# A change to a kernel

A Trainium2 kernel in raw Bass. Each change is traced through the code before it is run; then its result is given, and at the end why.

## The inputs

From the reference program:

~~~python
kernel_name = 'mk_adj_ffn_d1_adj_256_5d840a'
~~~

The reference program's inputs, by name, type and shape:

~~~text
x: float32 [4096, 256]
adj: int32 [4096, 4096]
L0_gnn_W: float32 [4, 256, 64]
L0_gnn_a: float32 [4, 128, 1]
L0_ffn_ln1_w: float32 [256]
L0_ffn_ln2_w: float32 [256]
L0_ffn_wq: float32 [256, 256]
L0_ffn_wk: float32 [128, 256]
L0_ffn_wv: float32 [128, 256]
L0_ffn_wo: float32 [256, 256]
L0_ffn_router_w: float32 [8, 256]
L0_ffn_w1: float32 [8, 682, 256]
L0_ffn_w2: float32 [8, 256, 682]
L0_ffn_w3: float32 [8, 682, 256]
~~~

## The kernel

This version passes the check below. Parts that the changes do not touch are left out, as marked.

~~~python
from contextlib import ExitStack
import numpy as np
import concourse.bass as bass
from concourse import mybir
P = 128
N = 4096
C = 256
KC = C // P
NT = N // P
CH = 512
NC = N // CH
TPC = CH // P
H = 4
D = C // H
# ... lines 15 to 20 left out
E = 8
# ... lines 22 to 24 left out
UPW = MF * 2 * P + 64 + MR
MT = MF + 1
EW = KC * UPW + MT * C
TOK = 256
TT = TOK // P
RW = C + E + 1
NS = N // TOK
SLOTS = 2 * N // TOK + E - 1
RANK = slice(0, E)
# ... lines 34 to 38 left out
EXPERT = slice(REGION.stop, REGION.stop + E)
PAD = slice(EXPERT.stop, EXPERT.stop + TT)
PLAN_COLS = PAD.stop
# ... lines 42 to 44 left out
AX = mybir.AxisListType
F32 = mybir.dt.float32
BF16 = mybir.dt.bfloat16
U32 = mybir.dt.uint32
# ... lines 49 to 52 left out
    def sb(self, name, shape, dt=F32):
        return self.ctx.enter_context(self.nc.sbuf_tensor(name, shape, dt))
# ... lines 55 to 57 left out
    def sem(self, name):
        if not self.sems:
            self.ctx.callback(self.clear)
        self.sems.append(self.nc.alloc_semaphore(name=name))
        return self.sems[-1]
# ... lines 63 to 67 left out
        self.eng, self.sem, self.n = eng, sem, 0
    def step(self, ins):
        self.n += 1
        ins.then_inc(self.sem, 1)
        self.eng.wait_ge(self.sem, self.n)
def spread(ap, axis, count):
    ap = ap.unsqueeze(axis)
    shape = list(ap.shape)
    shape[axis] = count
    return ap.to_broadcast(shape)
def inverse_root(chain, v, root, y, t, roots_out, n, done=None):
    chain.eng.wait_ge(roots_out, n)
    chain.step(chain.eng.reciprocal(y, root))
    chain.step(chain.eng.tensor_tensor(t, y, y, ALU.mult))
    chain.step(chain.eng.tensor_tensor(t, t, v, ALU.mult))
    chain.step(chain.eng.tensor_scalar(t, t, -0.5, 1.5, ALU.mult, ALU.add))
    last = chain.eng.tensor_tensor(y, y, t, ALU.mult)
    if done is None:
        chain.step(last)
    else:
        last.then_inc(done, 1)
def graph_prepare(nc, io, keep):
# ... lines 90 to 93 left out
    GROUPS = ((0, 1), (1, 3), (3, 5), (5, 7), (7, 8))
    GROUP_AFTER = {0: 1, 2: 2, 4: 3, 6: 4}
    with ExitStack() as ctx:
# ... lines 97 to 105 left out
        rows = shared[:, 7 * NT * H:8 * NT * H]
        a_t = m.sb("gp_a", [D, 2 * H])
        ident = m.sb("gp_ident", [P, P])
# ... lines 109 to 111 left out
        var = m.sb("gp_var", [P, NT])
        tmp = m.sb("gp_tmp", [P, NT])
        root = m.sb("gp_root", [P, NT])
# ... lines 115 to 125 left out
        loaded = m.sem("gp_loaded")
# ... lines 127 to 131 left out
        set_up = m.sem("gp_set_up")
        stats_done = m.sem("gp_stats_done")
        var_done = m.sem("gp_var_done")
        root_done = m.sem("gp_root_done")
# ... lines 136 to 143 left out
        rows_kept = m.sem("gp_rows_kept")
# ... lines 145 to 149 left out
        exps_done = m.sem("gp_exps_done")
# ... lines 151 to 155 left out
        stored = m.sem("gp_stored")
# ... lines 157 to 228 left out
        def _(act):
            def roots(g):
                of = slice(GROUPS[g][0] * TPC, GROUPS[g][1] * TPC)
                act.wait_ge(var_done, g + 1)
                act.activation(root[:, of], var[:, of], ACT.Sqrt).then_inc(root_done, 1)
# ... lines 234 to 338 left out
def layer_norm_tail(chain, st, mu, var, tmp, var_done, raw_var=None):
# ... lines 340 to 350 left out
def graph_attention(nc, io, keep):
    QUAD = 4
# ... lines 353 to 358 left out
    QP = QH // PIECES
# ... lines 360 to 366 left out
    with ExitStack() as ctx:
# ... lines 368 to 380 left out
        rows_in = [m.sem(f"ga_rows_in{h}") for h in range(H)]
# ... lines 382 to 389 left out
        stored = m.sem("ga_stored")
# ... lines 391 to 453 left out
        def _(dve):
# ... lines 455 to 495 left out
            def edges(quad):
                at = quad % QP * QUAD
# ... lines 498 to 541 left out
        last = pe.matmul(out, ll, rh, start=False, stop=stop and k == n - 1, skip_group_check=shared)
    return last
def project_qkv(nc, io, keep):
    with ExitStack() as ctx:
# ... lines 546 to 552 left out
        ident = m.sb("pq_ident", [P, P])
# ... lines 554 to 556 left out
        var = m.sb("pq_var", [P, NT])
        tmp = m.sb("pq_tmp", [P, NT])
        root = m.sb("pq_root", [P, NT])
# ... lines 560 to 563 left out
        hn = m.sb("pq_hn", [P, TPC, C])
# ... lines 565 to 574 left out
        loaded = m.sem("pq_loaded")
# ... lines 576 to 582 left out
        root_done = m.sem("pq_root_done")
        y_done = m.sem("pq_y_done")
        scales_done = m.sem("pq_scales_done")
        ms_done = m.sem("pq_ms_done")
        root2_done = m.sem("pq_root2_done")
        hn_done = m.sem("pq_hn_done")
# ... lines 589 to 602 left out
        stored = m.sem("pq_stored")
# ... lines 604 to 606 left out
        GROUPS = ((0, TPC), (TPC, NT))
# ... lines 608 to 615 left out
        def _(sp):
            def load_trig(c, b):
                sp.dma_start(trig[b][:], io["trig"][:, :, bass.ds(c * CH, CH)]).then_inc(trig_in[b], 16)
            def chunk(c, b, pair, last):
# ... lines 620 to 623 left out
                at = bass.ds(c * CH, CH)
# ... lines 625 to 654 left out
        def _(act):
            def high_part(c, b):
                act.wait_ge(turned, c + 1)
                for k in range(KC):
                    act.activation(hh[b][:, k, :], ps_t[k][:], ACT.Copy, scale=ln1[:, k:k + 1]).then_inc(hh_done, 1)
# ... lines 660 to 667 left out
            def roots(g):
                of = slice(*GROUPS[g])
                act.wait_ge(var_done, g + 1)
                act.activation(root[:, of], var[:, of], ACT.Sqrt).then_inc(root_done, 1)
                act.wait_ge(ms_done, g + 1)
                act.activation(root[:, of], mean_square[:, of], ACT.Sqrt).then_inc(root2_done, 1)
                act.wait_ge(scales_done, g + 1)
# ... lines 675 to 729 left out
        def _(dve):
            chain = Chain(dve, dve_steps)
            def low_part(c, b):
                for k in range(KC):
                    dve.wait_ge(hh_done, c * KC + (k + 1))
                    dve.scalar_tensor_tensor(hl[b][:, k, :], ps_t[k][:], ln1[:, k:k + 1], hh[b][:, k, :].bitcast(F32), ALU.mult,
                                             ALU.subtract).then_inc(hl_done, 1)
            def chunk(c, b, pair, last):
                dve.wait_ge(trig_in[b], pair * 16 + 16)
                dve.wait_ge(moved[b], pair * (16 * MOVES))
                for j in range(3):
# ... lines 741 to 751 left out
                    dve.tensor_tensor(rl[b][:, j, :], ta[:, j, :], rh[b][:, j, :].bitcast(F32), ALU.subtract).then_inc(rl_done, 1)
                dve.wait_ge(vh_done, c + 1)
                vt = va[:, bass.ds(c * TPC, TPC), :, :].rearrange("p t g d -> p (t g) d")
                dve.tensor_tensor(vt[:, :, DA:DA + D], ps_v[:].rearrange("p (t g d) -> p (t g) d", g=KV, d=D),
                                  vt[:, :, 0:D].bitcast(F32), ALU.subtract).then_inc(vl_done, 1)
# ... lines 757 to 761 left out
            def scales(g):
# ... lines 763 to 769 left out
                dve.tensor_scalar(mean_square[:, of], mean_square[:, of], 1e-6, None, ALU.add).then_inc(ms_done, 1)
# ... lines 771 to 774 left out
            dve.wait_ge(loaded, 16 * LOADS)
            dve.wait_ge(wh_done, 1)
            dve.tensor_tensor(wl[:], raw[:], wh[:].bitcast(F32), ALU.subtract).then_inc(wl_done, 1)
# ... lines 778 to 784 left out
def sequence_attention(nc, io, keep):
    QB = 6
    SCORES_AHEAD = 2
# ... lines 788 to 793 stand in the diff
    R = len(ROUNDS)
    first = [(n, it, kc, CH if kc < c else (it + 1) * P) for n, (_, c, _) in enumerate(ROUNDS) for it in range(TPC) for kc in range(c + 1)]
    second = [(n, kt, max(0, kt - c * TPC) * P) for n, (_, c, _) in enumerate(ROUNDS) for kt in range((c + 1) * TPC)]
# ... lines 797 to 799 left out
    def first_plan():
        due = [max(0, begin[n] - MAXIMA_AHEAD) if n != 2 else begin[n] - SPREAD_AHEAD - 1 for n in range(R)]
        now, left, plan = begin[2], 0.0, []
# ... lines 803 to 809 left out
    plan = first_plan()
    assert plan[-1].stop == T
    closes = {begin[n + 1] - 1: n for n in range(R)}
    with ExitStack() as ctx:
        m = Pool(nc, ctx)
        identb = m.sb("sa_identb", [P, P], BF16)
        ident = m.sb("sa_ident", [P, P])
# ... lines 817 to 861 left out
        stored = [m.sem(f"sa_stored{b}") for b in range(2)]
        block = ctx.enter_context(nc.Block())
        @block.sync
        def _(sp):
            def load_kv(g, w):
                rows = slice(g * D, (g + 1) * D)
                tiles = slice(PIECES_KV[w][0] * TPC, PIECES_KV[w][1] * TPC)
                at = slice(tiles.start * P, tiles.stop * P)
                done = kv_in[g][w]
                sp.dma_start(ks[g][0:D, at].bitcast(F32), io["k_high"][rows, at]).then_inc(done, 16)
                sp.dma_start(ks[g][D:P, at].bitcast(F32), io["k_low"][rows, at]).then_inc(done, 16)
                sp.dma_start(kb[g][0:D, at].bitcast(F32), io["k_high"][rows, at]).then_inc(done, 16)
                sp.dma_start(va[g][:, tiles].bitcast(F32), io["va"][g, :, tiles, :]).then_inc(done, 16)
            def load_q(n):
                g, c, b = ROUNDS[n]
                head, at = slice((2 * g + b) * D, (2 * g + b + 1) * D), slice(c * CH, (c + 1) * CH)
                sp.dma_start(qa[n % QB][0:D, :].bitcast(F32), io["q_high"][head, at]).then_inc(q_in[n % QB], 16)
                sp.dma_start(qa[n % QB][D:P, :].bitcast(F32), io["q_high"][head, at]).then_inc(q_in[n % QB], 16)
                sp.dma_start(qb[n % QB][0:D, :].bitcast(F32), io["q_low"][head, at]).then_inc(q_in[n % QB], 16)
            load_q(0)
            load_kv(0, 0)
            sp.dma_start(ident[:], io["ident"]).then_inc(const_in, 16)
# ... lines 884 to 890 left out
            for n, (g, c, b) in enumerate(ROUNDS):
# ... lines 892 to 896 left out
                sp.dma_start(io["ya"][c * CH:(c + 1) * CH, col:col + D].rearrange("(t p) d -> p t d", p=P), yo[n % 2][:]).then_inc(stored[n % 2], 16)
# ... lines 898 to 900 left out
                if n in BLANKED_AT:
                    if n == BLANKED_AT.start:
# ... lines 903 to 908 stand in the diff
        @block.gpsimd
        def _(pool):
            pool.memset(onesf[:], 1.0).then_inc(ones_set, 1)
            for tile, name in ((identb, "ident"), (late_k, "late_k"), (late_q, "late_q")):
                pool.dma_start(tile[:], io[name]).then_inc(cast_in, 16)
            pool.wait_ge(const_in, 16)
            def diagonals(n):
# ... lines 916 to 918 left out
                for it in range(TPC):
                    pool.tensor_scalar(dg[n % 2][:, it, :], ident[:], m4[n % 2][:, it:it + 1], -1.0, ALU.mult, ALU.mult).then_inc(diag_done, 1)
# ... lines 921 to 1008 left out
        def _(act):
# ... lines 1010 to 1021 left out
            def keep_sums(n):
# ... lines 1023 to 1025 left out
                act.activation(ysb[:], ps_y[0:DA, :], ACT.Copy).then_inc(y_kept, 1)
            keep_shift(0)
            for t in range(T):
                n, kt, lo = second[t]
                act.wait_ge(full_scored, t + 1)
                act.activation(ps_s[t % 3][:, lo:CH], ps_s[t % 3][:, lo:CH], ACT.Exp, scale=D ** -0.5).then_inc(exp_done, 1)
# ... lines 1032 to 1038 left out
                act.activation(ph[t % 3][:, lo:CH], ps_s[t % 3][:, lo:CH], ACT.Copy).then_inc(ph_done, 1)
            keep_sums(R - 1)
        @block.vector
        def _(dve):
            def maximum(f):
                n, it, kc, cols = first[f]
                dve.wait_ge(scored[f % 2], f // 2 + 1)
                dve.tensor_reduce(mx[n % 2][:, it, kc:kc + 1], ps_n[f % 2][:, 0:cols], AX.X, ALU.max).then_inc(part_max[f % 2], 1)
                if f in closes:
# ... lines 1048 to 1051 left out
                    dve.tensor_reduce(m4[n % 2][:], mx[n % 2][:, :, 0:ROUNDS[n][1] + 1], AX.X, ALU.max).then_inc(max_done, 1)
            def finish(n):
                dve.wait_ge(y_turned, n + 1)
                px = ps_x[:, 0:TPC * DA].rearrange("p (t d) -> p t d", d=DA)
                dve.reciprocal(rec[:].unsqueeze(2), px[:, :, D:DA]).then_inc(rec_done, 1)
                dve.wait_ge(rec_done, n + 1)
                if n >= 2:
                    dve.wait_ge(stored[n % 2], 16 * (n // 2))
                dve.tensor_tensor(yo[n % 2][:], px[:, :, 0:D], spread(rec[:], 2, D), ALU.mult).then_inc(y_done, 1)
# ... lines 1061 to 1063 left out
            for t in range(T):
                n, kt, lo = second[t]
                dve.wait_ge(ph_done, t + 1)
                dve.tensor_tensor(pl[t % 3][:, lo:CH], ps_s[t % 3][:, lo:CH], ph[t % 3][:, lo:CH].bitcast(F32),
                                  ALU.subtract).then_inc(pl_done, 1)
                for f in plan[t]:
                    maximum(f)
                if n > 0 and t == begin[n] + 2:
# ... lines 1072 to 1101 stand in the diff
        h2l = m.sb("jr_h2l", [P, KC, CH], F32R)
        hn = m.sb("jr_hn", [P, NT, RW])
# ... lines 1104 to 1116 stand in the diff
        both = m.sb("jr_both", [P, 2, MOST, E])
        chosen = m.sb("jr_chosen", [P, NT, E], BF16)
        sofar = m.sb("jr_sofar", [P, E])
        added = m.sb("jr_added", [P, E])
        sofar_b = [m.sb(f"jr_sofar_b{g}", [P, E], BF16) for g in range(G)]
        old = m.sb("jr_old", [P, MOST, E])
        place = m.sb("jr_place", [P, 2, MOST])
# ... lines 1124 to 1131 left out
        owner = m.sb("jr_owner", [P, SLOTS])
        base = m.sb("jr_base", [P, SLOTS])
        room = m.sb("jr_room", [P, SLOTS])
        valid = m.sb("jr_valid", [P, TT, SLOTS])
        ps_a = m.bank("jr_ps_a", F32, 2)
        ps_h = m.bank("jr_ps_h", F32, 2)
# ... lines 1138 to 1148 stand in the diff
        ah_done = m.sem("jr_ah_done")
        al_done = m.sem("jr_al_done")
# ... lines 1151 to 1155 left out
        h2l_done = m.sem("jr_h2l_done")
        scored = m.sem("jr_scored")
# ... lines 1158 to 1165 stand in the diff
        shifted = m.sem("jr_shifted")
        exps_done = m.sem("jr_exps_done")
        chosen_done = m.sem("jr_chosen_done")
        weights_done = m.sem("jr_weights_done")
# ... lines 1170 to 1176 left out
        expert_low = m.sem("jr_expert_low")
        block = ctx.enter_context(nc.Block())
# ... lines 1179 to 1194 stand in the diff
            for c in range(3, NC):
                sp.wait_ge(ya_turned, c - 2)
                load(c)
            sp.wait_ge(pads_stored, 32)
        @block.gpsimd
        def _(pool):
# ... lines 1201 to 1207 stand in the diff
                pool.wait_ge(places_done, g + 1)
                pool.wait_ge(hn_done, g + 1)
                pool.wait_ge(weights_done, g + 1)
                for i in range(size(g)):
                    for r in range(2):
                        pool.indirect_dma_start(io["sorted_rows"], bass.IndirectOffsetOnAxis(place_at[:, g, r, i:i + 1], 0),
                                                hn[:, group_tiles(g).start + i, :], None).then_inc(scattered, 16)
            for g in range(G):
                if g == G - 1:
                    pool.wait_ge(owners_done, 1)
                    for b in range(2):
# ... lines 1219 to 1224 stand in the diff
        def _(pe):
            def turn_ya(c):
                pe.wait_ge(ya_in[c % 3], 16 * (c // 3 + 1))
# ... lines 1228 to 1243 left out
            def turn_y(c):
                pe.wait_ge(y2_done, c + 1)
                if c > 0:
# ... lines 1247 to 1253 stand in the diff
                pe.wait_ge(h2l_done, KC * (c + 1))
                if c > 0:
                    pe.wait_ge(lg_kept, c)
# ... lines 1257 to 1263 left out
            def rank(g):
                n, first = size(g), group_tiles(g).start
                pe.wait_ge(chosen_done, g + 1)
                if g > 0:
                    pe.wait_ge(places_done, g)
                out = ps_r[:, 0:n * E].rearrange("p (t e) -> p t e", e=E)
                last = pe.matmul(out, before[:], chosen[:, first:first + n, :], start=True, stop=False)
                for i in range(n - 1):
                    last = pe.matmul(out[:, i + 1:n, :], ones[:], spread(chosen[:, first + i, :], 1, n - 1 - i), start=False,
                                     stop=g == 0 and i == n - 2)
                if g > 0:
                    last = pe.matmul(out, ones[:], spread(sofar_b[g - 1][:], 1, n), start=False, stop=True)
                last.then_inc(ranked, 1)
            pe.wait_ge(loaded, 16 * LOADS)
# ... lines 1278 to 1280 left out
            for c in range(NC + 1):
# ... lines 1282 to 1287 left out
                if c < NC:
# ... lines 1289 to 1291 left out
                if c == 0:
                    pe.wait_ge(cast_in, 16)
# ... lines 1294 to 1301 stand in the diff
        def _(act):
            act.wait_ge(loaded, 16 * LOADS)
            act.activation(woh[:], wo[:], ACT.Copy).then_inc(high_done, 1)
            act.activation(wrh[:], wr[:], ACT.Copy).then_inc(high_done, 1)
            def high_part(c):
                act.wait_ge(ya_turned, c + 1)
                if c >= 2:
                    act.wait_ge(joined, c - 1)
                act.activation(ah[c % 2][:].rearrange("p k n -> p (k n)"), ps_a[:], ACT.Copy).then_inc(ah_done, 1)
            def keep_scores(c):
# ... lines 1312 to 1314 left out
                act.activation(lt[:], ps_l[0:E, :], ACT.Copy).then_inc(lt_kept, 1)
            def squares(c):
                act.wait_ge(y2_done, c + 1)
                if c > 0:
# ... lines 1319 to 1325 stand in the diff
                if c > 0:
# ... lines 1327 to 1335 stand in the diff
            def rows(g):
# ... lines 1337 to 1358 stand in the diff
        def _(dve):
            chain = Chain(dve, steps)
            chain.step(dve.memset(sofar[:], 0.0))
            dve.wait_ge(high_done, 2)
            dve.tensor_tensor(wol[:], wo[:], woh[:].bitcast(F32), ALU.subtract).then_inc(low_done, 1)
            dve.tensor_tensor(wrl[:], wr[:], wrh[:].bitcast(F32), ALU.subtract).then_inc(low_done, 1)
            def low_part(c):
                dve.wait_ge(ah_done, c + 1)
                dve.tensor_tensor(al[c % 2][:].rearrange("p k n -> p (k n)"), ps_a[:], ah[c % 2][:].rearrange("p k n -> p (k n)").bitcast(F32),
# ... lines 1368 to 1374 stand in the diff
                    dve.wait_ge(h2h_done, KC * c + (k + 1))
                    dve.scalar_tensor_tensor(h2l[:, k, :], ps_h[:, k * CH:(k + 1) * CH], ln2[:, k:k + 1], h2h[:, k, :].bitcast(F32),
                                             ALU.mult, ALU.subtract).then_inc(h2l_done, 1)
# ... lines 1378 to 1416 stand in the diff
            def put(g):
                n = size(g)
                dve.wait_ge(ranked, g + 1)
                chain.step(dve.tensor_tensor(old[:, 0:n], ps_r[:, 0:n * E].rearrange("p (t e) -> p t e", e=E),
                                             spread(plan[:, REGION], 1, n), ALU.add))
                chain.step(dve.tensor_tensor(both[:, :, 0:n], picks[:, :, 0:n], spread(old[:, 0:n], 1, 2), ALU.mult))
                chain.step(dve.tensor_reduce(place[:, :, 0:n], both[:, :, 0:n], AX.X, ALU.add))
                dve.tensor_copy(place_at[:, g, :, 0:n], place[:, :, 0:n]).then_inc(places_done, 1)
# ... lines 1425 to 1443 stand in the diff
            chain.step(dve.tensor_tensor(over[:], spread(count[:], 2, NS), spread(plan[:, EDGES], 1, E), ALU.is_gt))
            chain.step(dve.tensor_reduce(slots[:], over[:], AX.X, ALU.add))
            chain.step(dve.tensor_tensor(sums[:], spread(slots[:], 1, E), plan[:, UPTO].rearrange("p (a b) -> p a b", b=E), ALU.mult))
            chain.step(dve.tensor_reduce(end[:], sums[:], AX.X, ALU.add))
            chain.step(dve.tensor_tensor(ended[:], spread(end[:], 1, SLOTS), spread(plan[:, SLOT], 2, E), ALU.is_le))
            chain.step(dve.tensor_reduce(owner[:], ended[:], AX.X, ALU.add))
# ... lines 1450 to 1455 left out
            chain.step(dve.scalar_tensor_tensor(begun[:], begun[:], -float(TOK), plan[:, REGION], ALU.mult, ALU.add))
            chain.step(dve.tensor_tensor(ended[:], keep.own[:], spread(begun[:], 1, SLOTS), ALU.mult))
            chain.step(dve.tensor_reduce(base[:], ended[:], AX.X, ALU.add))
            chain.step(dve.tensor_tensor(ended[:], keep.own[:], spread(count[:], 1, SLOTS), ALU.mult))
            chain.step(dve.tensor_reduce(room[:], ended[:], AX.X, ALU.add))
            chain.step(dve.scalar_tensor_tensor(base[:], plan[:, SLOT], float(TOK), base[:], ALU.mult, ALU.add))
            chain.step(dve.scalar_tensor_tensor(room[:], plan[:, SLOT], -float(TOK), room[:], ALU.mult, ALU.add))
            chain.step(dve.tensor_tensor(valid[:], spread(room[:], 1, TT), spread(plan[:, PAD], 2, SLOTS), ALU.is_gt))
            chain.step(dve.scalar_tensor_tensor(valid[:], spread(base[:], 1, TT), -float(E * N), valid[:], ALU.add, ALU.mult))
# ... lines 1465 to 1470 stand in the diff
def experts(nc, io, keep):
    UNITS = MT // 2
    STEPS = SLOTS * UNITS
    PER_SLOT = 2 * UNITS
    RB = 4
    with ExitStack() as ctx:
# ... lines 1477 to 1483 stand in the diff
        xl = [m.sb(f"ex_xl{b}", [P, KC, TOK], F32R) for b in range(2)]
        silu = [m.sb(f"ex_silu{b}", [P, 2, TOK]) for b in range(2)]
# ... lines 1486 to 1488 left out
        out = [m.sb(f"ex_out{b}", [P, TT, C]) for b in range(2)]
        ps_g = [m.bank(f"ex_ps_g{b}") for b in range(2)]
        ps_u = [m.bank(f"ex_ps_u{b}") for b in range(2)]
        ps_o = m.bank("ex_ps_o")
# ... lines 1493 to 1499 stand in the diff
        turned = m.sem("ex_turned")
        xh_done = m.sem("ex_xh_done")
# ... lines 1502 to 1528 left out
        def _(sp):
            sp.dma_start(ident[:], io["ident"]).then_inc(loaded, 16)
# ... lines 1531 to 1540 stand in the diff
                pool.wait_ge(moved, 16 * TT * s)
                pool.wait_ge(out_done, TT * (s + 1))
# ... lines 1543 to 1550 stand in the diff
                pool.dma_start(io["out"][c * CH:(c + 1) * CH, :].rearrange("(t p) f -> p t f", p=P), keep.y[:, c * TPC:(c + 1) * TPC, :],
                               accum_op=ALU.add).then_inc(y_added, 16)
            for s in range(SLOTS):
                if s + 2 < SLOTS:
# ... lines 1555 to 1559 left out
                    if s + 2 >= RB:
# ... lines 1561 to 1567 stand in the diff
            pool.wait_ge(moved, 16 * TT * SLOTS)
        @block.tensor
        def _(pe):
            def turn(s):
                pe.wait_ge(rows_in[s % RB], 16 * TT * (s // RB + 1))
# ... lines 1573 to 1578 left out
            def up(u):
# ... lines 1580 to 1587 left out
                for half in range(2):
                    mt = 2 * j + half
                    at = slice(half * TOK, (half + 1) * TOK)
# ... lines 1591 to 1597 left out
            def down(u):
# ... lines 1599 to 1601 left out
                if s > 0:
                    pe.wait_ge(low_split, (s - 1) * PER_SLOT + 2 * j + 2)
                    if j == 0:
                        pe.wait_ge(out_done, TT * s)
                for half in range(2):
                    mt = 2 * j + half
                    n, at = tall(mt), KC * UPW + mt * C
# ... lines 1609 to 1614 left out
            pe.wait_ge(loaded, 32)
# ... lines 1616 to 1626 left out
        def _(act):
# ... lines 1628 to 1639 left out
            def high_part(u):
                act.wait_ge(prod_done, u + 1)
                if u >= 3:
                    act.wait_ge(down_done, u - 2)
                act.activation(ph[u % 3][:], prod[u % 2][:], ACT.Copy).then_inc(ph_done, 1)
# ... lines 1645 to 1652 left out
            def keep_out(s):
# ... lines 1654 to 1657 left out
                for it in range(TT):
                    act.activation(out[s % 2][:, it, :], ps_o[:, it * C:(it + 1) * C], ACT.Copy,
                                   scale=share[s % 3][:, it:it + 1]).then_inc(out_done, 1)
# ... lines 1661 to 1679 left out
        def _(dve):
# ... lines 1681 to 1701 left out
            def low_part(u):
                dve.wait_ge(ph_done, u + 1)
                dve.tensor_tensor(pl[u % 3][:], prod[u % 2][:], ph[u % 3][:].bitcast(F32), ALU.subtract).then_inc(pl_done, 1)
            def split_weights(s, j):
                b = s % 2
                for n, of in enumerate((up_weights, down_weights)):
                    dve.wait_ge(high_split, (s - 1) * PER_SLOT + 2 * j + n + 1)
                    dve.tensor_tensor(of(keep.wl[b], j), of(keep.raw[b], j), of(keep.wh[b], j).bitcast(F32), ALU.subtract).then_inc(low_split, 1)
# ... lines 1710 to 1731 left out
def build(nc, io):
    scratch(nc, io)
    keep = Keep()
    with ExitStack() as ctx:
        g = Pool(nc, ctx)
        keep.s = g.sb("s", [P, NT, 2, H])
        keep.ef = g.sb("ef", [P, NT, H, 2])
        keep.mean = g.sb("mean_wh", [P, C])
        keep.ge = g.sb("ge", [P, NT * H, GW], BF16)
        keep.gf = g.sb("gf", [P, NT * H, GW], BF16)
        keep.edge = [g.sb(f"edge{b}", [P, NT // 4, CH], BF16) for b in range(5)]
        keep.adj_in = [g.sem(f"adj_in{b}") for b in range(6)]
        graph_prepare(nc, io, keep)
        graph_attention(nc, io, keep)
    keep = Keep()
    with ExitStack() as ctx:
# ... lines 1748 to 1753 stand in the diff
        keep.owner_row = g.sb("owner_row", [P, SLOTS], U32)
# ... lines 1755 to 1760 stand in the diff
        experts(nc, io, keep)
def lay_out(inputs):
# ... lines 1763 to 1774 left out
    for t in range(MF):
        rows = slice(t * P, (t + 1) * P)
# ... lines 1777 to 1793 left out
    plan = np.zeros((P, PLAN_COLS), np.float32)
# ... lines 1795 to 1828 left out
    io = {name: nc.dram_tensor(name, a.shape, mybir.dt.from_np(a.dtype), kind="ExternalInput").ap() for name, a in arrays.items()}
# ... lines 1830 to 1832 left out
~~~

## The check

Each version is built for the chip and then run in the instruction-level simulator with its race detector on. The run must end, and the outputs must be finite and agree with the reference within bounds. A version can fail by a data race, a semaphore race, a deadlock, NaN or inf, wrong values, a read of memory that it has not written, or a refusal by the build. The simulator fills memory that was never written with NaN and refuses most reads of bytes that still belong to an earlier tile. The race detector takes semaphore waits and drains, with what follows from them, as order. Queue order serves between TensorE's matmuls and transposes, except in the row-tile case below; on another engine it does not order a compute instruction's write after an earlier compute instruction's read, whatever the distance. It also counts as data races, when nothing orders them, two engines on one PSUM bank and 32-partition quadrant, reads included; two matmuls from different row tiles of one tiling mode into one bank and quadrant; and two Pool instructions in which different Q7 cores both read or both write the same 16 partitions, the cores being counted from each operand's start partition. A wait on an engine's compute instruction covers its earlier compute instructions. Most reads of SBUF or PSUM bytes last written under another tensor's name are refused, padding included.

## Change 1, to the kernel above

~~~diff
--- before.py
+++ after.py
@@ -788,6 +788,7 @@
     SPREAD_AHEAD = 5
     MAXIMA_AHEAD = 9
     BLANKED_AT = range(8, 24)
+    PREFETCHED_AT = 26
     BLANK = E * N // len(BLANKED_AT)
     PIECES_KV = ((0, 1), (1, 2), (2, 4), (4, 8))
     ROUNDS = [(0, c, b) for c in range(NC) for b in range(2)] + [(1, c, b) for c in reversed(range(NC)) for b in range(2)]
@@ -903,6 +904,15 @@
                         sp.wait_ge(zeros_set, 1)
                     at = (n - BLANKED_AT.start) * BLANK
                     sp.dma_start(io["sorted_rows"][at:at + BLANK, :].rearrange("(p r) f -> p (r f)", p=P), zeros[:]).then_inc(blanked, 16)
+                if n == PREFETCHED_AT:
+                    for tile, name in ((keep.ident, "ident"), (keep.wr, "w_r"), (keep.wo, "w_o"), (keep.ln2, "ln2"), (keep.plan, "plan")):
+                        src = io[name].rearrange("(k p) o -> p k o", p=P) if name in ("w_r", "w_o") else io[name]
+                        sp.dma_start(tile[:], src).then_inc(keep.loaded, 16)
+                    for i in range(3):
+                        c = NC - 1 - i
+                        for b in range(2):
+                            sp.wait_ge(stored[b], 16 * (ROUNDS.index((1, c, b)) // 2 + 1))
+                        sp.dma_start(keep.ya[i][:], io["ya"][c * CH:(c + 1) * CH, :].rearrange("(t p) f -> p t f", p=P)).then_inc(keep.ya_in[i], 16)
             for b in range(2):
                 sp.wait_ge(stored[b], 8 * R)
             sp.wait_ge(blanked, 16 * len(BLANKED_AT))
@@ -1072,30 +1082,28 @@
                     finish(n - 1)
             finish(R - 1)
 def join_and_route(nc, io, keep):
-    GROUPS = ((0,), (1, 2), (3, 4, 5), (6, 7))
+    GROUPS = ((0,), (1, 2), (3, 4), (5, 6), (7,))
     G = len(GROUPS)
     closes = {chunks[-1]: g for g, chunks in enumerate(GROUPS)}
     def group_tiles(g):
         return slice(GROUPS[g][0] * TPC, (GROUPS[g][-1] + 1) * TPC)
     def size(g):
         return len(GROUPS[g]) * TPC
+    def chunk_at(i):
+        return NC - 1 - i
     MOST = max(size(g) for g in range(G))
     with ExitStack() as ctx:
         m = Pool(nc, ctx)
         y = keep.y
-        ident = m.sb("jr_ident", [P, P])
-        wo = m.sb("jr_wo", [P, KC, C])
+        ident, wo, wr, ln2, plan, ya, ya_in, loaded = (keep.ident, keep.wo, keep.wr, keep.ln2, keep.plan, keep.ya, keep.ya_in,
+                                                       keep.loaded)
         woh = m.sb("jr_woh", [P, KC, C], F32R)
         wol = m.sb("jr_wol", [P, KC, C], F32R)
-        wr = m.sb("jr_wr", [P, KC, E])
         wrh = m.sb("jr_wrh", [P, KC, E], F32R)
         wrl = m.sb("jr_wrl", [P, KC, E], F32R)
-        ln2 = m.sb("jr_ln2", [P, KC])
-        plan = m.sb("jr_plan", [P, PLAN_COLS])
         before = m.sb("jr_before", [P, P], BF16)
         ones = m.sb("jr_ones", [P, P], BF16)
         pads = m.sb("jr_pads", [P, TT, RW])
-        ya = [m.sb(f"jr_ya{b}", [P, TPC, C]) for b in range(3)]
         ah = [m.sb(f"jr_ah{b}", [P, KC, CH], F32R) for b in range(2)]
         al = [m.sb(f"jr_al{b}", [P, KC, CH], F32R) for b in range(2)]
         h2h = m.sb("jr_h2h", [P, KC, CH], F32R)
@@ -1104,13 +1112,14 @@
         junk = m.sb("jr_junk", [P, TPC, C])
         sq = m.sb("jr_sq", [P, NT])
         var = m.sb("jr_var", [P, NT])
-        root = m.sb("jr_root", [P, NT])
         r2 = m.sb("jr_r2", [P, NT])
         tmp = m.sb("jr_tmp", [P, NT])
         lt = m.sb("jr_lt", [E, CH])
         lg = m.sb("jr_lg", [P, NT, E])
         w8 = m.sb("jr_w8", [P, MOST, E])
         one = m.sb("jr_one", [P, MOST])
+        most = m.sb("jr_most", [P, MOST])
+        total = m.sb("jr_total", [P, MOST])
         top = m.sb("jr_top", [P, MOST])
         pick = m.sb("jr_pick", [P, MOST, E])
         picks = m.sb("jr_picks", [P, 2, MOST, E])
@@ -1138,11 +1147,9 @@
         ps_y = m.bank("jr_ps_y", F32, 2)
         ps_l = m.bank("jr_ps_l")
         ps_r = m.bank("jr_ps_r")
-        loaded = m.sem("jr_loaded")
         cast_in = m.sem("jr_cast_in")
         set_up = m.sem("jr_set_up")
         pads_stored = m.sem("jr_pads_stored")
-        ya_in = [m.sem(f"jr_ya_in{b}") for b in range(3)]
         high_done = m.sem("jr_high_done")
         low_done = m.sem("jr_low_done")
         ya_turned = m.sem("jr_ya_turned")
@@ -1158,8 +1165,6 @@
         lt_kept = m.sem("jr_lt_kept")
         lt_turned = m.sem("jr_lt_turned")
         lg_kept = m.sem("jr_lg_kept")
-        ms_done = m.sem("jr_ms_done")
-        root_done = m.sem("jr_root_done")
         r2_done = m.sem("jr_r2_done")
         hn_done = m.sem("jr_hn_done")
         steps = m.sem("jr_steps")
@@ -1179,16 +1184,9 @@
         LOADS = 5
         @block.sync
         def _(sp):
-            def load(c):
-                sp.dma_start(ya[c % 3][:], io["ya"][c * CH:(c + 1) * CH, :].rearrange("(t p) f -> p t f", p=P)).then_inc(ya_in[c % 3], 16)
-            load(0)
-            sp.dma_start(ident[:], io["ident"]).then_inc(loaded, 16)
-            sp.dma_start(wo[:], io["w_o"].rearrange("(k p) o -> p k o", p=P)).then_inc(loaded, 16)
-            sp.dma_start(wr[:], io["w_r"].rearrange("(k p) o -> p k o", p=P)).then_inc(loaded, 16)
-            sp.dma_start(ln2[:], io["ln2"]).then_inc(loaded, 16)
-            sp.dma_start(plan[:], io["plan"]).then_inc(loaded, 16)
-            for c in range(1, 3):
-                load(c)
+            def load(i):
+                at = slice(chunk_at(i) * CH, (chunk_at(i) + 1) * CH)
+                sp.dma_start(ya[i % 3][:], io["ya"][at, :].rearrange("(t p) f -> p t f", p=P)).then_inc(ya_in[i % 3], 16)
             sp.wait_ge(set_up, 4)
             sp.dma_start(io["sorted_rows"][E * N:E * N + TT * P, :].rearrange("(t p) f -> p t f", p=P), pads[:]).then_inc(pads_stored, 16)
             sp.dma_start(io["out"][N:N + TT * P, :].rearrange("(t p) f -> p t f", p=P), pads[:, :, 0:C]).then_inc(pads_stored, 16)
@@ -1201,7 +1199,7 @@
             pool.dma_start(before[:], io["before"]).then_inc(cast_in, 16)
             pool.memset(ones[:], 1.0).then_inc(set_up, 1)
             pool.memset(pads[:], 0.0).then_inc(set_up, 1)
-            pool.iota(hn[:, :, C + E:RW].bitcast(U32), [[P, NT]], base=0, channel_multiplier=1).then_inc(set_up, 1)
+            pool.iota(hn[:, :, C + E:RW].bitcast(U32), [[-CH, NC], [P, TPC]], base=(NC - 1) * CH, channel_multiplier=1).then_inc(set_up, 1)
             pool.wait_ge(set_up, 3)
             pool.iota(pads[:, :, C + E:RW].bitcast(U32), [[P, TT]], base=N, channel_multiplier=1).then_inc(set_up, 1)
             def scatter(g):
@@ -1219,6 +1217,9 @@
                         gather_expert(pool, io, keep, b).then_inc(expert_in[b], 16)
                 scatter(g)
             pool.wait_ge(scattered, 16 * 2 * NT)
+            for s in range(2):
+                for t in range(TT):
+                    gather_rows(pool, io, keep, keep.rows[s], s, t).then_inc(keep.rows_in[s], 16)
             for b in range(2):
                 pool.wait_ge(expert_in[b], 16)
         @block.tensor
@@ -1247,7 +1248,7 @@
                     pe.wait_ge(h2l_done, KC * c)
                 for k in range(KC):
                     for it in range(TPC):
-                        last = pe.transpose(ps_h[:, k * CH + it * P:k * CH + (it + 1) * P], y[:, c * TPC + it, k * P:(k + 1) * P], ident[:])
+                        last = pe.transpose(ps_h[:, k * CH + it * P:k * CH + (it + 1) * P], y[:, chunk_at(c) * TPC + it, k * P:(k + 1) * P], ident[:])
                 last.then_inc(y_turned, 1)
             def score(c):
                 pe.wait_ge(h2h_done, KC * (c + 1))
@@ -1294,8 +1295,7 @@
                     pe.wait_ge(set_up, 3)
                 if c - 2 in closes:
                     rank(closes[c - 2])
-            for c in range(NC - 1, NC):
-                rank(closes[c])
+            rank(G - 1)
             pe.wait_ge(places_done, G)
             pe.matmul(ps_r[:, 0:E], ones[:], sofar_b[G - 1][:], start=True, stop=True).then_inc(counted, 1)
         @block.scalar
@@ -1319,7 +1319,7 @@
                     act.wait_ge(sq_done, c)
                 for it in range(TPC):
                     t = c * TPC + it
-                    last = act.activation(junk[:, it, :], y[:, t, :], ACT.Square, accum_out=sq[:, t:t + 1])
+                    last = act.activation(junk[:, it, :], y[:, chunk_at(c) * TPC + it, :], ACT.Square, accum_out=sq[:, t:t + 1])
                 last.then_inc(sq_done, 1)
             def high_rows(c):
                 act.wait_ge(y_turned, c + 1)
@@ -1327,9 +1327,6 @@
                     act.wait_ge(scored, c)
                 for k in range(KC):
                     act.activation(h2h[:, k, :], ps_h[:, k * CH:(k + 1) * CH], ACT.Copy, scale=ln2[:, k:k + 1]).then_inc(h2h_done, 1)
-            def roots(g):
-                act.wait_ge(ms_done, g + 1)
-                act.activation(root[:, group_tiles(g)], var[:, group_tiles(g)], ACT.Sqrt).then_inc(root_done, 1)
             def exps(g):
                 act.wait_ge(shifted, g + 1)
                 act.activation(lg[:, group_tiles(g), :], lg[:, group_tiles(g), :], ACT.Exp).then_inc(exps_done, 1)
@@ -1337,22 +1334,24 @@
                 act.wait_ge(r2_done, g + 1)
                 act.wait_ge(set_up, 3)
                 for t in range(group_tiles(g).start, group_tiles(g).stop):
-                    last = act.activation(hn[:, t, 0:C], y[:, t, :], ACT.Copy, scale=r2[:, t:t + 1])
+                    last = act.activation(hn[:, t, 0:C], y[:, chunk_at(t // TPC) * TPC + t % TPC, :], ACT.Copy, scale=r2[:, t:t + 1])
                 last.then_inc(hn_done, 1)
             high_part(0)
             for c in range(NC + 1):
-                if c - 1 in closes:
-                    roots(closes[c - 1])
                 if c + 1 < NC:
                     high_part(c + 1)
+                if c - 2 in closes:
+                    rows(closes[c - 2])
                 if c >= 1:
                     keep_scores(c - 1)
                 if c < NC:
                     high_rows(c)
+                if c - 2 in closes:
+                    exps(closes[c - 2])
+                if c < NC:
                     squares(c)
-                if c - 1 in closes:
-                    exps(closes[c - 1])
-                    rows(closes[c - 1])
+            rows(G - 1)
+            exps(G - 1)
             act.wait_ge(expert_in[0], 16)
             act.activation(keep.wh[0][:], keep.raw[0][:], ACT.Copy).then_inc(expert_high, 1)
         @block.vector
@@ -1368,7 +1367,7 @@
                                   ALU.subtract).then_inc(al_done, 1)
             def add(c):
                 dve.wait_ge(joined, c + 1)
-                yt = y[:, c * TPC:(c + 1) * TPC, :]
+                yt = y[:, chunk_at(c) * TPC:(chunk_at(c) + 1) * TPC, :]
                 dve.tensor_tensor(yt, yt, ps_y[:].rearrange("p (t f) -> p t f", f=C), ALU.add).then_inc(y2_done, 1)
             def low_rows(c):
                 for k in range(KC):
@@ -1378,39 +1377,45 @@
             def keep_scores(c):
                 dve.wait_ge(lt_turned, c + 1)
                 dve.tensor_copy(lg[:, c * TPC:(c + 1) * TPC, :], ps_l[:, 0:TPC * E].rearrange("p (t e) -> p t e", e=E)).then_inc(lg_kept, 1)
-            def mean_squares(g):
+            def best(g, weights, out):
+                n, rank = size(g), spread(plan[:, RANK], 1, size(g))
+                chain.step(dve.tensor_tensor(pick[:, 0:n], weights, spread(most[:, 0:n], 2, E), ALU.is_equal))
+                chain.step(dve.tensor_tensor(pick[:, 0:n], pick[:, 0:n], rank, ALU.mult))
+                chain.step(dve.tensor_reduce(one[:, 0:n], pick[:, 0:n], AX.X, ALU.max))
+                chain.step(dve.tensor_tensor(out, spread(one[:, 0:n], 2, E), rank, ALU.is_equal))
+            def scale_scores(g):
+                at, n = group_tiles(g), size(g)
                 dve.wait_ge(sq_done, GROUPS[g][-1] + 1)
-                dve.tensor_scalar(var[:, group_tiles(g)], sq[:, group_tiles(g)], 1.0 / C, 1e-6, ALU.mult, ALU.add).then_inc(ms_done, 1)
-            def route(g):
+                chain.step(dve.tensor_scalar(var[:, at], sq[:, at], 1.0 / C, 1e-6, ALU.mult, ALU.add))
+                chain.step(dve.tensor_scalar(r2[:, at], var[:, at], -0.5, None, ALU.mult))
+                chain.step(dve.tensor_tensor(tmp[:, at], r2[:, at], r2[:, at], ALU.mult))
+                chain.step(dve.tensor_tensor(tmp[:, at], tmp[:, at], var[:, at], ALU.mult))
+                chain.step(dve.tensor_scalar(tmp[:, at], tmp[:, at], -0.5, 1.5, ALU.mult, ALU.add))
+                dve.tensor_tensor(r2[:, at], r2[:, at], tmp[:, at], ALU.mult).then_inc(r2_done, 1)
+                dve.wait_ge(r2_done, g + 1)
+                dve.wait_ge(lg_kept, GROUPS[g][-1] + 1)
+                chain.step(dve.tensor_tensor(lg[:, at, :], lg[:, at, :], spread(r2[:, at], 2, E), ALU.mult))
+                chain.step(dve.tensor_reduce(most[:, 0:n], lg[:, at, :], AX.X, ALU.max))
+            def choose(g):
                 at, n = group_tiles(g), size(g)
-                logits, rank = lg[:, at, :], spread(plan[:, RANK], 1, n)
-                inverse_root(chain, var[:, at], root[:, at], r2[:, at], tmp[:, at], root_done, g + 1)
-                dve.wait_ge(lg_kept, GROUPS[g][-1] + 1)
-                dve.tensor_tensor(logits, logits, spread(r2[:, at], 2, E), ALU.mult).then_inc(r2_done, 1)
-                dve.wait_ge(r2_done, g + 1)
-                chain.step(dve.tensor_reduce(one[:, 0:n], logits, AX.X, ALU.max))
-                dve.tensor_tensor(logits, logits, spread(one[:, 0:n], 2, E), ALU.subtract).then_inc(shifted, 1)
-                dve.wait_ge(exps_done, g + 1)
-                chain.step(dve.tensor_reduce(one[:, 0:n], logits, AX.X, ALU.add))
-                chain.step(dve.reciprocal(one[:, 0:n], one[:, 0:n]))
-                chain.step(dve.tensor_tensor(logits, logits, spread(one[:, 0:n], 2, E), ALU.mult))
-                def choose(weights, out):
-                    chain.step(dve.tensor_reduce(top[:, 0:n], weights, AX.X, ALU.max))
-                    chain.step(dve.tensor_tensor(pick[:, 0:n], weights, spread(top[:, 0:n], 2, E), ALU.is_equal))
-                    chain.step(dve.tensor_tensor(pick[:, 0:n], pick[:, 0:n], rank, ALU.mult))
-                    chain.step(dve.tensor_reduce(one[:, 0:n], pick[:, 0:n], AX.X, ALU.max))
-                    chain.step(dve.tensor_tensor(out, spread(one[:, 0:n], 2, E), rank, ALU.is_equal))
-                choose(logits, picks[:, 0, 0:n])
-                chain.step(dve.scalar_tensor_tensor(w8[:, 0:n], picks[:, 0, 0:n], -2.0, logits, ALU.mult, ALU.add))
-                choose(w8[:, 0:n], picks[:, 1, 0:n])
+                best(g, lg[:, at, :], picks[:, 0, 0:n])
+                chain.step(dve.scalar_tensor_tensor(w8[:, 0:n], picks[:, 0, 0:n], -3e38, lg[:, at, :], ALU.mult, ALU.add))
+                dve.tensor_tensor(lg[:, at, :], lg[:, at, :], spread(most[:, 0:n], 2, E), ALU.subtract).then_inc(shifted, 1)
+                dve.wait_ge(shifted, g + 1)
+                chain.step(dve.tensor_reduce(most[:, 0:n], w8[:, 0:n], AX.X, ALU.max))
+                best(g, w8[:, 0:n], picks[:, 1, 0:n])
                 chain.step(dve.tensor_tensor(pick[:, 0:n], picks[:, 0, 0:n], picks[:, 1, 0:n], ALU.add))
                 chain.step(dve.tensor_copy(chosen[:, at, :], pick[:, 0:n]))
                 chain.step(dve.tensor_reduce(added[:], pick[:, 0:n].rearrange("p t e -> p e t"), AX.X, ALU.add))
                 chain.step(dve.tensor_tensor(sofar[:], sofar[:], added[:], ALU.add))
                 dve.tensor_copy(sofar_b[g][:], sofar[:]).then_inc(chosen_done, 1)
-                chain.step(dve.tensor_tensor(w8[:, 0:n], logits, pick[:, 0:n], ALU.mult))
+            def weigh(g):
+                at, n = group_tiles(g), size(g)
+                dve.wait_ge(exps_done, g + 1)
+                chain.step(dve.tensor_reduce(total[:, 0:n], lg[:, at, :], AX.X, ALU.add))
+                chain.step(dve.tensor_tensor(w8[:, 0:n], lg[:, at, :], pick[:, 0:n], ALU.mult))
                 chain.step(dve.tensor_reduce(one[:, 0:n], w8[:, 0:n], AX.X, ALU.add))
-                chain.step(dve.tensor_scalar(one[:, 0:n], one[:, 0:n], 1e-9, None, ALU.add))
+                chain.step(dve.scalar_tensor_tensor(one[:, 0:n], total[:, 0:n], 1e-9, one[:, 0:n], ALU.mult, ALU.add))
                 chain.step(dve.reciprocal(one[:, 0:n], one[:, 0:n]))
                 dve.tensor_tensor(hn[:, at, C:C + E], w8[:, 0:n], spread(one[:, 0:n], 2, E), ALU.mult).then_inc(weights_done, 1)
                 dve.wait_ge(weights_done, g + 1)
@@ -1425,19 +1430,26 @@
                 dve.wait_ge(places_done, g + 1)
             low_part(0)
             for c in range(NC + 1):
-                if c - 1 in closes:
-                    mean_squares(closes[c - 1])
+                if c - 3 in closes:
+                    put(closes[c - 3])
                 if c + 1 < NC:
                     low_part(c + 1)
+                if c - 2 in closes:
+                    scale_scores(closes[c - 2])
                 if c < NC:
                     add(c)
+                if c - 2 in closes:
+                    choose(closes[c - 2])
+                if c < NC:
                     low_rows(c)
+                if c - 2 in closes:
+                    weigh(closes[c - 2])
                 if c >= 1:
                     keep_scores(c - 1)
-                if c - 2 in closes:
-                    put(closes[c - 2])
-                if c - 1 in closes:
-                    route(closes[c - 1])
+            put(closes[NC - 2])
+            scale_scores(G - 1)
+            choose(G - 1)
+            weigh(G - 1)
             put(G - 1)
             dve.wait_ge(counted, 1)
             chain.step(dve.tensor_copy(count[:], ps_r[:, 0:E]))
@@ -1465,6 +1477,8 @@
             chain.step(dve.scalar_tensor_tensor(keep.rows_at[:], valid[:], float(E * N), spread(plan[:, PAD], 2, SLOTS), ALU.add, ALU.add))
             dve.wait_ge(expert_high, 1)
             dve.tensor_tensor(keep.wl[0][:], keep.raw[0][:], keep.wh[0][:].bitcast(F32), ALU.subtract).then_inc(expert_low, 1)
+def gather_rows(pool, io, keep, rows, slot, t):
+    return pool.indirect_dma_start(rows[:, t, :], None, io["sorted_rows"], bass.IndirectOffsetOnAxis(keep.rows_at[:, t, slot:slot + 1], 0))
 def gather_expert(pool, io, keep, slot):
     return pool.indirect_dma_start(keep.raw[slot % 2][:], None, io["w_experts"],
                                    bass.IndirectOffsetOnAxis(keep.owner_row[:, slot:slot + 1], 0))
@@ -1477,7 +1491,7 @@
         m = Pool(nc, ctx)
         ident = m.sb("ex_ident", [P, P])
         ln2 = m.sb("ex_ln2", [P, KC])
-        rows = [m.sb(f"ex_rows{b}", [P, TT, RW]) for b in range(RB)]
+        rows = keep.rows + [m.sb(f"ex_rows{b}", [P, TT, RW]) for b in range(len(keep.rows), RB)]
         mine = m.sb("ex_mine", [P, TT, E])
         share = [m.sb(f"ex_share{b}", [P, TT]) for b in range(3)]
         xh = [m.sb(f"ex_xh{b}", [P, KC, TOK], F32R) for b in range(2)]
@@ -1493,7 +1507,7 @@
         ps_x = [m.bank(f"ex_ps_x{k}") for k in range(KC)]
         loaded = m.sem("ex_loaded")
         blank = m.sem("ex_blank")
-        rows_in = [m.sem(f"ex_rows_in{b}") for b in range(RB)]
+        rows_in = keep.rows_in
         mine_done = m.sem("ex_mine_done")
         share_done = m.sem("ex_share_done")
         y_added = m.sem("ex_y_added")
@@ -1531,10 +1545,9 @@
             sp.dma_start(ln2[:], io["ln2"]).then_inc(loaded, 16)
         @block.gpsimd
         def _(pool):
-            def gather_rows(s):
+            def gather(s):
                 for t in range(TT):
-                    pool.indirect_dma_start(rows[s % RB][:, t, :], None, io["sorted_rows"],
-                                            bass.IndirectOffsetOnAxis(keep.rows_at[:, t, s:s + 1], 0)).then_inc(rows_in[s % RB], 16)
+                    gather_rows(pool, io, keep, rows[s % RB], s, t).then_inc(rows_in[s % RB], 16)
             def add_out(s):
                 if s == 0:
                     pool.wait_ge(y_added, 16 * NC)
@@ -1543,8 +1556,6 @@
                 for t in range(TT):
                     pool.indirect_dma_start(io["out"], bass.IndirectOffsetOnAxis(rows[s % RB][:, t, C + E:RW].bitcast(U32), 0),
                                             out[s % 2][:, t, :], None, compute_op=ALU.add).then_inc(moved, 16)
-            gather_rows(0)
-            gather_rows(1)
             for b in range(2):
                 pool.memset(prod[b][:], 0.0).then_inc(blank, 1)
             for c in range(NC):
@@ -1561,7 +1572,7 @@
                         pool.wait_ge(moved, 16 * TT * (s + 3 - RB))
                         pool.wait_ge(turned, s + 3 - RB)
                         pool.wait_ge(share_done, s + 3 - RB)
-                    gather_rows(s + 2)
+                    gather(s + 2)
                 if s > 0:
                     add_out(s - 1)
             add_out(SLOTS - 1)
@@ -1748,6 +1759,14 @@
         g = Pool(nc, ctx)
         keep.y = g.sb("y", [P, NT, C])
         project_qkv(nc, io, keep)
+        keep.ident = g.sb("ident_kept", [P, P])
+        keep.wo = g.sb("w_out", [P, KC, C])
+        keep.wr = g.sb("w_router", [P, KC, E])
+        keep.ln2 = g.sb("ln2_kept", [P, KC])
+        keep.plan = g.sb("plan_kept", [P, PLAN_COLS])
+        keep.ya = [g.sb(f"ya_kept{b}", [P, TPC, C]) for b in range(3)]
+        keep.loaded = g.sem("kept_loaded")
+        keep.ya_in = [g.sem(f"ya_in{b}") for b in range(3)]
         sequence_attention(nc, io, keep)
         keep.own = g.sb("own", [P, SLOTS, E])
         keep.rows_at = g.sb("rows_at", [P, TT, SLOTS], U32)
@@ -1755,6 +1774,8 @@
         keep.raw = [g.sb(f"expert_raw{b}", [P, EW]) for b in range(2)]
         keep.wh = [g.sb("expert_high0", [P, EW], F32R)]
         keep.wl = [g.sb("expert_low0", [P, EW], F32R)]
+        keep.rows = [g.sb(f"rows_kept{b}", [P, TT, RW]) for b in range(2)]
+        keep.rows_in = [g.sem(f"rows_in{b}") for b in range(4)]
         join_and_route(nc, io, keep)
         keep.wh.append(g.sb("expert_high1", [P, EW], F32R))
         keep.wl.append(g.sb("expert_low1", [P, EW], F32R))
~~~

### Trace

1. Hunks in order.
- Sequence attention: adds `PREFETCHED_AT = 26`. SP loads five constants on `keep.loaded` and three `ya` chunks on `keep.ya_in`.
- Join, set-up: five groups, reversed chunks through `chunk_at`, constants and `ya` taken from `keep`. `root` and two semaphores go; `most` and `total` come.
- Join, SP: the first loads are gone. Pool: a new iota pattern, and `gather_rows` into `keep.rows` at the end.
- Join, PE: `y` is read at `chunk_at(c)`, and the tail is `rank(G - 1)`. ACT: the square roots are gone, and rows and exps are reordered.
- Join, DVE: `route` becomes `best`, `scale_scores`, `choose` and `weigh`, with `put` at `c - 3`.
- Experts: `rows` and `rows_in` come from `keep`, and the first two gathers are gone. Build: new tensors and semaphores.

2. Can the prefetch of `ya` read unfinished rows? `ROUNDS.index((1, 7, 0))` is 16, so the wait is 16 * 9 = 144 on `stored[0]`; index 17 gives 144 on `stored[1]`. Chunk 6 needs 160 and chunk 5 needs 176. At n = 26 the 14th store on `stored[0]` has been issued (224), so SP does not stall for ever. The group 0 stores of those rows, n = 10 to 15, are earlier counts. Can two stores mix in one count? `dve.wait_ge(stored[n % 2], 16 * (n // 2))` stands before each `y_done` from n = 2 on, so the stores of one semaphore are serial.

3. Are the kept buffers waited for in the join? PE has `pe.wait_ge(loaded, 16 * LOADS)` with five loads, 80. ACT has the same wait. DVE reads `wo` and `wr` after `high_done` 2, which follows ACT's wait. `ya_in[c % 3]` at 16 * (c // 3 + 1) asks 16 for c = 0 to 2 (prefetched) and 32 for c = 3. `load(3)` waits for `ya_turned` 1, so the buffer is free. The semaphores belong to the outer pool, so the inner clears leave them alone. The space total cannot be formed.

4. Do the reversed chunks agree? `load(i)`, `add(c)`, `turn_y`, `squares` and `rows` all use `chunk_at`, while `sq`, `lg`, `r2` and `hn` use the position. Iota: base 3584, step -512 over eight, 128 over four. Position tile 0 gives 3584 + p, tile 4 gives 3072 + p, tile 31 gives 384 + p. The token number matches the row copied by `rows`. Order within an expert's region only permutes rows.

5. Do the engines lock up? `closes` is {0:0, 2:1, 4:2, 6:3, 7:4}.
- At c = 2, DVE runs `low_part(3)`, `scale_scores(0)`, `add(2)`, `choose(0)`, `low_rows(2)`, `weigh(0)`, `keep_scores(1)`. ACT runs `high_part(3)`, `rows(0)`, `keep_scores(1)`, `high_rows(2)`, `exps(0)`, `squares(2)`. `rows(0)` needs `r2_done` 1, which follows `ah_done` 4, already given by `high_part(3)`. `exps(0)` needs `shifted` 1, before which DVE needs only `joined` 3. `weigh(0)` needs `exps_done` 1, and ACT reaches it once `y_turned` 3 and `scored` 2 are in.
- PE `rank(0)` ends its trip 2, and `put(0)` is in DVE trip 3.
- c = 4 and 6 repeat this. At c = 8, `choose(3)` feeds `rank(3)`, which needs `places_done` 3 from `put(2)` at c = 7. After the loop come `put(3)`, then `choose(4)`, `rank(4)` and `put(4)`.
- The middle of PE's loop is left out; no printed wait closes a cycle.

6. Are the shared DVE buffers overwritten early? `picks` of g is read by `put(g)` at c = 3, 5, 7 and after the loop, always before `choose(g + 1)`. `pick` survives from `choose` to `weigh`, with only `low_rows` between. `most` is rewritten after `dve.wait_ge(shifted, g + 1)`. `chain.step` orders the others. Masking with -3e38 stays finite in fp32. `w8 / (sum + 1e-9 * total)` equals the old normalised weight.

7. What replaces the inverse root? Before, `inverse_root` took the reciprocal of ACT's Sqrt as seed y, then one step y * (1.5 - 0.5 * v * y * y). Now the seed is `dve.tensor_scalar(r2[:, at], var[:, at], -0.5, None, ALU.mult)`. That is -0.5 * v, not v to the power -0.5. By hand:
- v = 1: seed -0.5; tmp = 0.25 * 1 = 0.25, then 1.375; r2 = -0.6875, where 1 is right.
- v = 2: seed -1; tmp = 2, then 0.5; r2 = -0.5, where 0.707 is right.
- v = 0.25: seed -0.125; tmp = 0.0039, then 1.498; r2 = -0.187, where 2 is right.

For v below about 2.29 the factor is negative, and above that it grows as v to the fourth. Does a later line mend it? `lg` is multiplied by `spread(r2[:, at], 2, E)`, so a negative factor turns the order of the logits round and the two smallest are picked. `rows` scales `hn` by the same `r2`, so the expert inputs are wrong too. Everything stays finite: logits are shifted by their maximum before Exp, and the weight denominator is at least about 1e-9 times `total`. The finding holds for every token.

8. Is the early `gather_rows` ordered after `keep.rows_at` is written? Pool waits for `owners_done` 1, the `places_done`, `hn_done` and `weights_done` counts, and `scattered` 1024. DVE writes `rows_at` by a `chain.step` on `steps`, which Pool does not await. The line that gives `owners_done` is left out; the printed lines after it show no increment that Pool awaits. This is a second suspicion, a possible unordered read of the offset operand. In time DVE has about ten small operations left while Pool waits for the last group's scatters, so finished offsets are probably read.

9. Do the `rows_in` counts fit the experts? Slots 0 and 1 get 16 * TT = 32 each in the join, and PE asks `16 * TT * (s // RB + 1)` = 32. Slot 4 brings 64. `gather(s + 2)` begins at slot 2, so none is fetched twice.

10. Weighing. The prefetch, the group order, the chunk reversal and the expert counts hold. The seed by `ALU.mult` is wrong on every schedule and for every token, with finite results. The `rows_at` read is the rival, a data race if the offset read is tracked and nothing in the left-out lines orders it. The certain arithmetic fault is ranked first, and the forecast is wrong values.

Verdict before the run: it gives wrong values (chance of passing: 2 in 100).

### Result

The version failed with a data race.

~~~text
RaceCondition: Single-core race (core 0)
READ(rows_at) without proper synchronization with prior op WRITE(rows_at) which is DVE instruction #2873, but this READ is only synchronized with DVE instructions through #2860.
Prior Instruction I-21379 : DVE TensorScalarPtr wait:S[jr_steps]>=166 out=[dt.uint32@rows_at_set:[[78, 128], [1, 78]]] in=[dt.float32@jr_valid_set:[[78, 128], [1, 78]], 32768, dt.float32@plan_kept_set+144:[[146, 128], [1, 2], [0, 39]]] op0=AluOpType.add reverse0=False op1=AluOpType.add reverse1=False apply_transpose=False is_tensor_scalar_addr=False is_scalar_tensor_tensor=True is_tensor_tensor_scan=False negate_second_output=False  update:S[jr_steps]++1
Current Instruction I-20163 :  PL DMACopy out=[dt.float32@rows_kept0_set:[[530, 128], [1, 265]]] in=[dt.float32@sorted_rows_set:[[265, 33024], [1, 265]], dt.uint32@rows_at_set:[[78, 128], [1, 1]], R[Pool_last_index_20161]] queue=qPoolDynamic mode=Copy oob_is_err=True cce_op=AluOpType.bypass single_packet=False ant_dge_precooked=False  update:S[rows_in0]+=16
~~~

## Trying a fix

Step 8 found this race: DVE writes `rows_at` at `jr_steps` 166, which Pool's gather never awaits. It does not await SP's `pads_stored` 32 directly either. Both waits go before the gathers. Step 7's certain seed fault, `ALU.mult` for a power, is mended with them.

~~~diff
--- before.py
+++ after.py
@@ -1181,4 +1181,5 @@
         expert_high = m.sem("jr_expert_high")
         expert_low = m.sem("jr_expert_low")
+        rows_at_done = m.sem("jr_rows_at_done")
         block = ctx.enter_context(nc.Block())
         LOADS = 5
@@ -1218,4 +1219,6 @@
                 scatter(g)
             pool.wait_ge(scattered, 16 * 2 * NT)
+            pool.wait_ge(rows_at_done, 1)
+            pool.wait_ge(pads_stored, 32)
             for s in range(2):
                 for t in range(TT):
@@ -1388,5 +1391,5 @@
                 dve.wait_ge(sq_done, GROUPS[g][-1] + 1)
                 chain.step(dve.tensor_scalar(var[:, at], sq[:, at], 1.0 / C, 1e-6, ALU.mult, ALU.add))
-                chain.step(dve.tensor_scalar(r2[:, at], var[:, at], -0.5, None, ALU.mult))
+                chain.step(dve.tensor_scalar(r2[:, at], var[:, at], -0.5, None, ALU.pow))
                 chain.step(dve.tensor_tensor(tmp[:, at], r2[:, at], r2[:, at], ALU.mult))
                 chain.step(dve.tensor_tensor(tmp[:, at], tmp[:, at], var[:, at], ALU.mult))
@@ -1475,5 +1478,5 @@
             chain.step(dve.tensor_tensor(valid[:], spread(room[:], 1, TT), spread(plan[:, PAD], 2, SLOTS), ALU.is_gt))
             chain.step(dve.scalar_tensor_tensor(valid[:], spread(base[:], 1, TT), -float(E * N), valid[:], ALU.add, ALU.mult))
-            chain.step(dve.scalar_tensor_tensor(keep.rows_at[:], valid[:], float(E * N), spread(plan[:, PAD], 2, SLOTS), ALU.add, ALU.add))
+            dve.scalar_tensor_tensor(keep.rows_at[:], valid[:], float(E * N), spread(plan[:, PAD], 2, SLOTS), ALU.add, ALU.add).then_inc(rows_at_done, 1)
             dve.wait_ge(expert_high, 1)
             dve.tensor_tensor(keep.wl[0][:], keep.raw[0][:], keep.wh[0][:].bitcast(F32), ALU.subtract).then_inc(expert_low, 1)
~~~

Pool now waits for the DVE write of the offsets and for both pad stores, and neither depends on the row gathers, so no cycle arises. The seed becomes the inverse root, which the following step refines. One semaphore is added after two were removed. The main risks are whether the build and simulator accept the power operation, and another race behind this one in the kept buffers or the reordered groups. Chance of passing: 76 in 100.

The patched version was refused by the build.

~~~text
DOES NOT COMPILE: (TensorScalarPtr: I-20929)Source Kernel "kernel:"File "kernel.py",line 1393 [INTERNAL_ERROR] [NCC_IXCG864] ISA check failed
 6# 0x0000560BB9A6159B in bin/walrus_driver
[cut]
~~~

### A second try, on top of the first

The first try shows nothing of the race: the build stopped before any run. Its waits stand, but its seed patch fell short. The refusal names a TensorScalarPtr at line 1393. Counted from the hunk headers, `scale_scores` has its `r2` seed at 1390, and three added lines above make it 1393, so `ALU.pow` is what the ISA check rejects; the message is cut after the stack. The fault of step 7 remains: the seed must be a positive approximation of v to the power -0.5. Multiply and add can give it on the word of `var` read as a number: 1597463007 minus half the word. For v = 1 that is 1597463007 - 532676608 = 1064786399, about 0.966. One refinement leaves about 0.2 percent, so three are needed. This keeps the roots off ACT, as the change intends.

~~~diff
--- before.py
+++ after.py
@@ -1391,9 +1391,13 @@
                 dve.wait_ge(sq_done, GROUPS[g][-1] + 1)
                 chain.step(dve.tensor_scalar(var[:, at], sq[:, at], 1.0 / C, 1e-6, ALU.mult, ALU.add))
-                chain.step(dve.tensor_scalar(r2[:, at], var[:, at], -0.5, None, ALU.pow))
-                chain.step(dve.tensor_tensor(tmp[:, at], r2[:, at], r2[:, at], ALU.mult))
-                chain.step(dve.tensor_tensor(tmp[:, at], tmp[:, at], var[:, at], ALU.mult))
-                chain.step(dve.tensor_scalar(tmp[:, at], tmp[:, at], -0.5, 1.5, ALU.mult, ALU.add))
-                dve.tensor_tensor(r2[:, at], r2[:, at], tmp[:, at], ALU.mult).then_inc(r2_done, 1)
+                chain.step(dve.tensor_scalar(r2[:, at].bitcast(U32), var[:, at].bitcast(U32), -0.5, 1597463007.0, ALU.mult, ALU.add))
+                for i in range(3):
+                    chain.step(dve.tensor_tensor(tmp[:, at], r2[:, at], r2[:, at], ALU.mult))
+                    chain.step(dve.tensor_tensor(tmp[:, at], tmp[:, at], var[:, at], ALU.mult))
+                    chain.step(dve.tensor_scalar(tmp[:, at], tmp[:, at], -0.5, 1.5, ALU.mult, ALU.add))
+                    last = dve.tensor_tensor(r2[:, at], r2[:, at], tmp[:, at], ALU.mult)
+                    if i < 2:
+                        chain.step(last)
+                last.then_inc(r2_done, 1)
                 dve.wait_ge(r2_done, g + 1)
                 dve.wait_ge(lg_kept, GROUPS[g][-1] + 1)
~~~

VectorE converts integer operands to fp32, whose rounding moves the word too little to harm a seed, and the result is positive and fits `U32`. Three refinements bring the relative error near fp32 rounding. Every step is chained and `r2_done` still rises once per group. The risks are a refusal of the `U32` reading, a different conversion in the simulator, and a race behind the first, which the refused build left untested. Chance of passing: 77 in 100.

The patched version passed the check.

The run confirms the patched version as a whole, not on a chip. It cures both faults: the DVE write is awaited, and the seed approximates the inverse root. The `pads_stored` wait covers the pad stores directly; invalid slots point at pad rows. "So three are needed" is unproven, as fewer refinements were not run. The `jr_steps` 166 that the first try names is the count that the DVE write waits for; in change 1 the write itself raised it to 167.

## Why change 1 failed

A read on another engine needs a wait that covers the write itself. The rule comes from the message and the check. `scattered` counts Pool's own DMAs and adds nothing about later DVE work. Before the change the first gathers opened the `experts` program, after the join's `Block` had closed. That boundary stood between them and both the `rows_at` write and SP's pad stores, though its code is not printed.

The second fault has its own rule: this refinement needs a positive seed near the inverse root. The first try's refusal shows that the build does not take `ALU.pow` in this instruction, and the last try's seed reaches it with a multiply and an add.

A chip is exposed to the missing wait too: the Trainium skill's architecture page says engines run in parallel and synchronise only through semaphores. If DVE is late, the gathers take as row numbers whatever the bytes of `rows_at` held before. Whether that happens was not run.

The trace in hindsight. Step 8 found the pair and then let it go: "so finished offsets are probably read". It assumed that timing stands in for order. No printed increment that Pool awaits stands at or after the `rows_at` write, and `chain.step` increments only `steps`. The missing order holds on every schedule. The step also did not ask who writes the rows that the gathers read, such as SP's pad stores on `pads_stored`, which Pool does not await directly.

Step 10 called the seed "certain" and the race a "rival", and forecast wrong values. A detected race stops the run before outputs are compared, so the race should have come first.

Step 7's arithmetic recounts correctly, but no run showed its effect: the failing run ended in the race, the first try was refused by the build, and the patched version has another seed. "The finding holds for every token", repeated in step 10 as "for every token", is too strong. Above v of about 2.29 the factor is positive and keeps the order of the logits, and near v = 2.52 it even equals the right value.

To carry over. When a gather is moved from a later block into the block that computes its offsets, find the write of the offset tensor and a wait of the issuing engine that covers it, directly or through a chain of waits on other engines, and do the same for every store to the rows it reads; an earlier wait on the same engine does not cover a later write, and likely timing is not order.
